# A change to a kernel

A Trainium2 kernel in raw Bass. Each change is traced through the code before it is run; then its result is given, and at the end why.

## The inputs

From the reference program:

~~~python
kernel_name = 'mk_vit_tower_d2_tok_img1024_r4_3082a7'
~~~

The reference program's inputs, by name, type and shape:

~~~text
x: float32 [64, 3, 128, 128]
L0_tok_W: float32 [768, 256]
L0_tok_b: float32 [256]
L0_attn_qkv_w: float32 [768, 256]
L0_attn_qkv_b: float32 [768]
L0_attn_r_w1: float32 [64, 256]
L0_attn_r_b1: float32 [64]
L0_attn_r_w2: float32 [16, 64]
L0_attn_r_b2: float32 [16]
L0_ffn_w_gate: float32 [8, 256]
L0_ffn_w1: float32 [8, 256, 128]
L0_ffn_w2: float32 [8, 128, 256]
L0_ffn_w3: float32 [8, 256, 128]
L0_ffn_sw1: float32 [256, 256]
L0_ffn_sw2: float32 [256, 256]
L0_ffn_sw3: float32 [256, 256]
L0_ffn_expert_bias: float32 [8]
L1_attn_W_attn: float32 [256, 768]
L1_attn_W_proj: float32 [256, 256]
L1_ffn_w_up: float32 [1024, 256]
L1_ffn_w_down: float32 [256, 1024]
~~~

## The kernel

This version passes the check below. Parts that the changes do not touch are left out, as marked.

~~~python
from contextlib import ExitStack
import numpy as np
import concourse.bass as bass
from concourse import mybir
ALU = mybir.AluOpType
ACT = mybir.ActivationFunctionType
AX = mybir.AxisListType
F32 = mybir.dt.float32
BF16 = mybir.dt.bfloat16
F16 = mybir.dt.float16
P = 128
SLOTS = 8
IMGS = 8
L = 64
TILES = 4
TOK = IMGS * L
E = 256
C = E // P
# ... lines 19 to 24 left out
HID = 128
FF = 1024
NF = FF // P
# ... lines 28 to 36 left out
def build(nc, x, tokW, tokb, wqkv, bqk, bv, rW1, rb1, rW2, rb2, gateW, eb, w1, w3, w2, s1, s3, s2,
          wat, wpr, wup, wdn, ident, par, sel, delta, rev64, cmask, ridx, iota64, rev8, out):
    with ExitStack() as ctx:
        def sb(name, shape, dt=F32):
            return ctx.enter_context(nc.sbuf_tensor(name, shape, dt))
        def sem(name):
            return ctx.enter_context(nc.semaphore(name))
        PS = ctx.enter_context(nc.psum_tensor("PS", [P, 8, 512], F32))
# ... lines 45 to 58 left out
        ident_s = sb("ident_s", [P, P]); identb = sb("identb", [P, P], BF16); identh = sb("identh", [P, P], F16)
# ... lines 60 to 75 left out
        xn1 = sb("xn1", [P, TILES, E]); xn2 = sb("xn2", [P, TILES, E])
# ... lines 77 to 97 left out
        NT = SLOTS * TILES
        CH = 2 * NT
        RB = CH // 4
# ... lines 101 to 107 left out
        cmp = sb("cmp", [P, NT])
        wt = sb("wt", [P, CH]); ei = sb("ei", [P, 2 * NT]); gg = sb("gg", [P, 2 * NT])
        code = sb("code", [P, CH + RB])
        cnt = sb("cnt", [P, NX]); off = sb("off", [P, NX])
        AC = [sb("AT", [P, 64]), sb("CT", [P, 64])]
        tabA = sb("tabA", [64, 2, HID], F16)
        one_hot = s1_h[:, :, :, :].rearrange("p k c n -> p (k c n)").rearrange("p (k e) -> p k e", k=RB)
        one_hot_T = w1_s[0:64, :, :, :].rearrange("p e c h -> p (e c h)")[:, NH * L:2 * NH * L].bitcast(F16)
        wz = wup_s[:, :, :].rearrange("p c n -> p (c n)")
        tz = wdn_s[:, :, :].rearrange("p f n -> p (f n)")
# ... lines 118 to 126 stand in the diff
        wdn_f = wdn_s[:, :, :].rearrange("p f n -> p (f n)")
        half_q = wqkv_h[:, :, :, :].rearrange("p h c n -> p (h c n)")[:, 0:C * FF]
        half_t = tokW_h[:, :, :, :].rearrange("p h k n -> p (h k n)")[:, 0:NF * E]
        wup_t, wdn_t = half_q, half_t
        wup_h = half_q.rearrange("p (c n) -> p c n", c=C)
        wdn_h = half_t.rearrange("p (f n) -> p f n", f=NF)
# ... lines 133 to 146 left out
        x1_hi, x1_lo = x1b[:, :, 0:TOK + L], x1b[:, :, TOK + L:2 * (TOK + L)]
# ... lines 148 to 154 left out
        lin = (u, late)
# ... lines 156 to 162 left out
        g_areas = (w3_s[:, :, :, :].rearrange("p e c h -> p (e c h)"),
                   w1_s[:, :, :, :].rearrange("p e c h -> p (e c h)")[:, 0:2 * TOK],
                   wqkv_h[:, :, :, :].rearrange("p h c n -> p (h c n)")[:, C * FF:C * FF + 2 * TOK].bitcast(F32),
                   tokW_h[:, :, :, :].rearrange("p h k n -> p (h k n)")[:, NF * E:NF * E + 2 * TOK].bitcast(F32))
        g32 = [area[:, k * TOK:(k + 1) * TOK] for area in g_areas for k in range(area.shape[1] // TOK)]
        def sems(names):
            return (sem(n) for n in names.split())
        a_mm, abs_mm, abs_ok, acc_mm, b_mm, bias_ok, Bk_mm = sems("a_mm abs_mm abs_ok acc_mm b_mm bias_ok Bk_mm")
        Bk_out, Bq_mm, Bq_out, Bs_mm, Bv_mm, Bv_out = sems("Bk_out Bq_mm Bq_out Bs_mm Bv_mm Bv_out")
# ... lines 172 to 181 stand in the diff
        pt_mm, pt_out, pv_mm, q_mm, q_out = sems("pt_mm pt_out pv_mm q_mm q_out")
        r4_step, r8_mm, r8_ok, racc_ok, rden_ok = sems("r4_step r8_mm r8_ok racc_ok rden_ok")
        relu_ok, rg_ok, rg_step, rl_mm, routed_step = sems("relu_ok rg_ok rg_step rl_mm routed_step")
        routed_zero, rsg1, rstd1_ok, rstd2_ok, rstd3_ok = sems("routed_zero rsg1 rstd1_ok rstd2_ok rstd3_ok")
        rstd4_ok, rt1, rt2, s_mm, selk_ok, setup_b = sems("rstd4_ok rt1 rt2 s_mm selk_ok setup_b")
        setup_v, sh_mm, weighted_ok = sems("setup_v sh_mm weighted_ok")
        silu_step, smax, ss_mm, stored = sems("silu_step smax ss_mm stored")
        tab_lo_ok, tab_mm, tab_ok, tab_t, tabT_ok, th_neg = sems("tab_lo_ok tab_mm tab_ok tab_t tabT_ok th_neg")
        th_ok, th_set, thr_ok, top_step, tz_ok, u_ok = sems("th_ok th_set thr_ok top_step tz_ok u_ok")
        up_mm, V2_zero, v_mm, v_out, ve1_mv, ve1_ok = sems("up_mm V2_zero v_mm v_out ve1_mv ve1_ok")
        ve1_st, ve2_mv, ve2_ok, ve2_st, ve3_mv, ve3_ok = sems("ve1_st ve2_mv ve2_ok ve2_st ve3_mv ve3_ok")
        ve3_st, ve4_mv, ve4_ok, ve4_st, wz_ok, x3T_a = sems("ve3_st ve4_mv ve4_ok ve4_st wz_ok x3T_a")
        x3T_mm, x3T_v, x4T_a, x4T_mm, x4T_v, x8_ok, xn1_ok = sems("x3T_mm x3T_v x4T_a x4T_mm x4T_v x8_ok xn1_ok")
        xn2_ok, xn3_ok, xn4_ok, xT1_a, xT1_mm, xT1_v = sems("xn2_ok xn3_ok xn4_ok xT1_a xT1_mm xT1_v")
        xT1_w, xT2_a, xT2_mm, xT2_v, Y_mm, y_out = sems("xT1_w xT2_a xT2_mm xT2_v Y_mm y_out")
        yT_out, z_mm = sems("yT_out z_mm")
        def first(g):
            return isinstance(g, int) and g == 0
# ... lines 200 to 202 left out
        def after(chain, n=1):
# ... lines 204 to 215 left out
        LAST = SLOTS - 1
# ... lines 217 to 245 left out
        def _(pe):
# ... lines 247 to 259 left out
            def transpose_chunk(g, c, xn, bank, ready, done):
                for t in range(TILES):
                    if c == 0:
                        pe.wait_ge(ready, TILES * g + t + 1)
                    m = pe.transpose(PS[:, bank, t * P:(t + 1) * P], xn[:, t, c * P:(c + 1) * P], ident_s[:, :])
                m.then_inc(done, 1)
# ... lines 266 to 378 left out
            def attend_second(g, turn):
                weights_T(g, 2, 0)
                weights_T(g, 2, 1)
                values(g, 2, 0)
                weights_T(g, 3, 0)
                values(g, 2, 1)
                weights_T(g, 3, 1)
                turn(0)
                values(g, 3, 0)
                values(g, 3, 1)
                turn(1)
# ... lines 390 to 395 left out
            def A4(g, last):
# ... lines 397 to 405 left out
                if not last:
                    pe.wait_ge(h1_out, g + 2)
# ... lines 408 to 417 left out
                for t in range(TILES):
                    rows_product(PS[:, 5 + t // 2, (t % 2) * E:(t % 2 + 1) * E], (hs_hi, hs_lo),
                                 slice(t * P, (t + 1) * P), s2_h, slice(0, E), C).then_inc(sh_mm, 1)
# ... lines 421 to 443 left out
            def routed_tables():
# ... lines 445 to 453 left out
                pe.transpose(PS[0:64, 4, 0:P], AC[0][:, :], ident_s[:, :]).then_inc(tab_t, 1)
            def routed_count():
                pe.wait_ge(Bv_out, 2)
# ... lines 457 to 468 stand in the diff
                count = in_reg(pe, i + 1)
                pe.wait_ge(setup_v, 1)
                pe.wait_ge(oh_ok, count)
                for k in range(RB):
# ... lines 473 to 481 stand in the diff
                                      one_hot_T[:, k * P:(k + 1) * P], tabA[:, part, :],
                                      start=(part == 0), stop=(part == 1))
# ... lines 484 to 489 stand in the diff
                                  start=(e == 0), stop=(e == NX - 1))
                m.then_inc(r8_mm, 1)
            def B1_qk(g, before):
# ... lines 493 to 498 stand in the diff
                        pe.wait_ge(h5_ok, TILES * (g - 2) + 2 * c + 2)
                    elif not first(g) and c == 0:
                        pe.wait_ge(h4_ok, 1)
                    proj_T(7 - c, wat_h, c * P, (x1_hi, x1_lo), Bq_mm)
            def B1_v(g, tiles):
                halves_ = (x1_hi, x1_lo)
                for t in tiles:
                    if t == 0:
                        pe.wait_ge(Bq_out, 2 * g + 2)
                    elif t == 2:
                        pe.wait_ge(Bk1_out, 2 * g + 2)
                    for j in (2 * t, 2 * t + 1):
                        for n, ((wi, xi), c) in enumerate((pa, c) for pa in PASSES for c in range(C)):
                            wv = wat_h[:, wi, c, 2 * E:3 * E].rearrange("p (h e d) -> p e h d", e=2, d=HD)
                            for e in range(2):
                                m = pe.matmul(PS[e * L:(e + 1) * L, (7, 5)[t // 2], (j % 4) * P:(j % 4 + 1) * P],
                                              halves_[xi][:, c, j * L:(j + 1) * L], wv[:, e, :, :],
                                              start=(n == 0), stop=(n == 3 * C - 1))
                    m.then_inc(Bv_mm, 1)
            def B2_scores(g, t):
                if t == 0:
                    pe.wait_ge(Bk_out, 2 * g + 2)
# ... lines 521 to 527 stand in the diff
                              skip_group_check=True)
                for b in range(2):
                    for c in range(C):
                        for i in range(4):
                            at, r = t * P + b * L, slice(32 * i, 32 * i + 32)
# ... lines 533 to 535 left out
                m.then_inc(Bs_mm, 1)
            def B2_values(g, pair, bank):
                for t in (2 * pair, 2 * pair + 1):
                    pe.wait_ge(f2_ok, TILES * g + t + 1)
# ... lines 540 to 555 left out
            def B3_up(g, nxt):
                pe.wait_ge(x4T_a, 2 * g + 2)
                pe.wait_ge(x4T_v, 2 * g + 2)
                for f in range(NF):
                    if f == 2 and nxt:
                        pe.wait_ge(Bv_out, 4 * g + 8)
                    if f >= 3:
                        pe.wait_ge(g_ok, NF * g + f - 2)
                    for k, (part, c) in enumerate((part, c) for part in (x4_hi, x4_lo) for c in range(C)):
# ... lines 565 to 572 stand in the diff
                    for i in range(4):
                        at = t * P + 32 * i
                        m = pe.matmul(PS[32 * i:32 * i + 32, 6, t * 64:(t + 1) * 64], G_hi[:, f, at:at + 32],
                                      G_both[:, f, :, at:at + 32], start=(f == 0 and t == 0), stop=(f == NF - 1),
                                      tile_position=(0, 32 * i), skip_group_check=True)
                if f == NF - 1:
                    m.then_inc(ss_mm, 1)
            def B3_down(g, tiles):
                for t in tiles:
                    if t == 2:
                        pe.wait_ge(msq_ok, TILES * g + TILES)
                    for k, (part, f) in enumerate((part, f) for part in (G_hi, G_lo) for f in range(NF)):
                        m = pe.matmul(PS[:, 7 - t // 2, (t % 2) * E:(t % 2 + 1) * E],
                                      part[:, f, t * P:(t + 1) * P], wdn_h[:, f, :],
                                      start=(k == 0), stop=(k == 2 * NF - 1))
                    m.then_inc(dn_mm, 1)
# ... lines 589 to 596 stand in the diff
                                          start=(f == 0 and part is G_hi), stop=(f == NF - 1 and part is G_lo))
                        if f == NF - 1:
                            m.then_inc(dn_mm, 1)
            def slot_B(g, prev, nxt, routed=None):
                B2_scores(g, 2)
                if not prev:
                    routed_count()
# ... lines 604 to 611 stand in the diff
                    pe.wait_ge(tabT_ok, 2)
# ... lines 613 to 648 stand in the diff
                    B2_scores(g + 1, 0)
                    B2_scores(g + 1, 1)
                B3_up(g, nxt)
            scores(LAST, 1)
            pe.wait_ge(abs_ok, 2)
            pe.wait_ge(h3_ok, 2 * LAST + 1)
            pe.matmul(PS[:, 4, 0:2], ones[:, :], sabs[:, :], start=True, stop=True).then_inc(abs_mm, 1)
# ... lines 656 to 663 stand in the diff
            turn2(LAST, True)
            A4(LAST, True)
            pe.wait_ge(h3_ok, 2 * SLOTS + 1)
            B1_v(0, range(TILES))
            B2_scores(0, 0)
# ... lines 669 to 675 stand in the diff
            slot_B(LAST, True, False)
            B3_down_last(LAST)
        @block.scalar
        def _(act):
            def a_A2(g, patches=lambda: None, last_x4=lambda: None):
                for c in range(C):
                    act.wait_ge(xT1_mm, 2 * g + c + 1)
                    act.activation(x1_hi[:, c, 0:TOK], PS[:, 5 - c, :], ACT.Copy).then_inc(xT1_a, 1)
# ... lines 684 to 688 left out
                act.wait_ge(h1_mm, g + 1)
                act.activation(h1T[:, :], PS[0:64, 4, :], ACT.Relu, bias=rb1_s[:, :], scale=1 / WS).then_inc(h1_out, 1)
# ... lines 691 to 714 left out
            def turns(g, pair):
                for t in (2 * pair, 2 * pair + 1):
                    for half in range(2):
                        act.wait_ge(pt_mm, 2 * (TILES * g + t) + half + 1)
# ... lines 719 to 721 left out
            def x4_high(g):
                for c in range(C):
                    act.wait_ge(xT2_mm, 2 * g + c + 1)
                    act.activation(x4_hi[:, c, :], PS[:, 6 + c, :], ACT.Copy).then_inc(xT2_a, 1)
            def a_A4(g):
# ... lines 727 to 730 left out
                for c in range(C):
                    act.wait_ge(hs_ok, 2 * g + c + 1)
                    act.activation(hs_hi[:, c, :], hs[:, c * TOK:(c + 1) * TOK], ACT.Copy).then_inc(hs_high, 1)
            def high_weights(n0, n1):
                for w, hi, lo in splits[n0:n1]:
                    act.activation(hi, w, ACT.Copy, scale=WS).then_inc(high_w, 1)
            def high_patches(g):
# ... lines 738 to 740 left out
                for k in range(2):
                    ks = slice(k * KP // 2, (k + 1) * KP // 2)
                    act.activation(p_hi[:, ks, :], patch[:, ks, :], ACT.Copy).then_inc(p_hi_ok, 1)
# ... lines 744 to 764 left out
            def routed_tables():
                for n in range(2):
                    act.wait_ge(tab_mm, n + 1)
                    act.activation(AC[n][:, :], PS[:, 4 + 2 * n, 0:64], ACT.Copy).then_inc(tabT_ok, 1)
                act.wait_ge(tab_t, 1)
                act.activation(tabA[:, 0, :], PS[0:64, 4, 0:P], ACT.Copy).then_inc(tab_ok, 1)
            def one_hot_turned(g):
                act.wait_ge(ohT_mm, g)
                act.activation(one_hot_T, PH[0:64, :], ACT.Copy).then_inc(ohT_ok, 1)
            def routed_tanh(g, k):
                cols = slice(k * RB * HID // 2, (k + 1) * RB * HID // 2)
                act.wait_ge(wz_ok, 2 * g - 1 + k)
                act.activation(tz[:, cols], wz[:, cols], ACT.Tanh, scale=0.5).then_inc(tz_ok, 1)
# ... lines 778 to 784 stand in the diff
                    act.activation(kB[:, 1, :, e, :], PS[:, 5, :].rearrange("p (j q) -> p j q", q=L), ACT.Copy,
                                   scale=par_s[:, 2 + e:3 + e]).then_inc(Bk1_out, 1)
            def a_B1_q(g):
                for c in range(C):
                    act.wait_ge(Bq_mm, 2 * g + c + 1)
                    act.activation(qT[:, c, :], PS[:, 7 - c, :], ACT.Copy, scale=1 / WS).then_inc(Bq_out, 1)
            def a_B1_v(g, half):
                act.wait_ge(Bv_mm, TILES * g + 2 * half + 2)
                for e in range(2):
                    r = slice(e * L, (e + 1) * L)
                    act.activation(V2[r, 2 * half:2 * half + 2, :, :, e, :].rearrange("p t b h d -> p (t b) h d"),
                                   PS[r, (7, 5)[half], :].rearrange("p (j h d) -> p j h d", j=4, d=HD),
                                   ACT.Copy, scale=1 / WS).then_inc(Bv_out, 1)
            def relus(g, t):
                hb = (t % 2) * 256
                if not (first(g) and t < 2):
                    act.wait_ge(f2_ok, TILES * g + t - 1)
                act.wait_ge(Bs_mm, TILES * g + 2 * (t // 2) + 2)
                act.activation(relu_s[t % 2][:, :], PS[:, 0:4, hb:hb + 256], ACT.Relu).then_inc(relu_ok, 1)
            def lins(g, t):
                hb = (t % 2) * 256
                act.activation(lin[t % 2][:, :], PS[:, 0:4, hb:hb + 256], ACT.Relu, scale=-0.01).then_inc(lin_ok, 1)
# ... lines 807 to 810 left out
            def g_high(g, f):
                act.wait_ge(g_ok, NF * g + f + 1)
                act.activation(G_hi[:, f, :], g32[f], ACT.Copy).then_inc(gh_out, 1)
# ... lines 814 to 827 stand in the diff
            def slot_B(g, prev, nxt, routed=None):
                for t in (2, 3):
                    relus(g, t)
                    quads(g, t)
# ... lines 832 to 850 stand in the diff
                for c in range(C):
                    act.wait_ge(x4T_mm, 2 * g + c + 1)
                    act.activation(x4_hi[:, c, :], PS[:, 6 + c, :], ACT.Copy).then_inc(x4T_a, 1)
# ... lines 854 to 869 left out
            a_B1_v(0, 1)
# ... lines 871 to 880 stand in the diff
            slot_B(LAST, True, False)
        @block.gpsimd
        def _(pool):
# ... lines 884 to 915 left out
            def slot_B(g, prev, nxt, routed=None):
                if nxt:
                    p_rstd(ve3_ok, g + 2, ve, rstd, rstd3_ok)
                if prev:
# ... lines 920 to 930 stand in the diff
            slot_B(LAST, True, False)
            p_rg(LAST)
        @block.vector
        def _(dve):
            for buf, v in ((mhalf, -0.5), (phalf, 0.5), (ones, 1.0), (rW2_s, 0.0), (vbuf, 0.0)):
                dve.memset(buf[:], v).then_inc(setup_v, 1)
# ... lines 937 to 942 left out
            def setup_A():
# ... lines 944 to 951 left out
                dve.scalar_tensor_tensor(out=bv_h[32:64, :], in0=bv_s[32:64, :], scalar=WS, in1=bv_h[32:64, :],
                                         op0=ALU.mult, op1=ALU.subtract).then_inc(setup_v, 1)
# ... lines 954 to 960 left out
            def low_weights(n0, n1):
                for n, (w, hi, lo) in list(enumerate(splits))[n0:n1]:
                    dve.wait_ge(high_w, n + 1)
                    dve.scalar_tensor_tensor(out=lo, in0=w, scalar=WS, in1=hi, op0=ALU.mult, op1=ALU.subtract)\
                       .then_inc(low_w, 1)
# ... lines 966 to 971 stand in the diff
                dve.tensor_scalar(nthr[:, :], PS[:, 4, 0:2], -0.5 / (E * FF), None, ALU.mult).then_inc(th_set, 1)
                dve.wait_ge(th_set, 2)
                for n, (w, ternary) in enumerate(((wup_f, wup_t), (wdn_f, wdn_t))):
                    dve.tensor_scalar(spare[:, n, :], w, nthr[:, n:n + 1], None, ALU.is_lt).then_inc(th_neg, 1)
                    dve.wait_ge(th_neg, n + 1)
                    dve.scalar_tensor_tensor(out=ternary, in0=w, scalar=thr[:, n:n + 1], in1=spare[:, n, :],
                                             op0=ALU.is_gt, op1=ALU.subtract).then_inc(thr_ok, 1)
            def stats(g, st_, mv_, ve_, in_st, in_mv, in_ve, tiles=range(TILES)):
# ... lines 980 to 988 left out
                dve.tensor_scalar(ve_[:, ts], mv_[:, ts, 1], EPS, None, ALU.add).then_inc(in_ve, 1)
            def normalize(g, xn, mv_, scale, done, tiles=range(TILES)):
                for t in tiles:
                    dve.tensor_scalar(xn[:, t, :], H[:, TILES * g + t, :], mv_[:, t, 0:1], scale[:, t:t + 1],
                                      ALU.subtract, ALU.mult).then_inc(done, 1)
            def embed_h(g, p):
                dve.wait_ge(embed_mm, TILES * g + 2 * p + 2)
                at = TILES * g + 2 * p
                dve.scalar_tensor_tensor(out=H[:, bass.ds(at, 2), :], scalar=1 / WS,
                                         in0=PS[:, (7, 4)[p], :].rearrange("p (t n) -> p t n", t=2),
                                         in1=tokb_s[:, :].unsqueeze(1).broadcast_to([P, 2, E]),
                                         op0=ALU.mult, op1=ALU.add).then_inc(embed_out, 1)
# ... lines 1001 to 1015 left out
            def router_sigmoid(g):
                dve.wait_ge(rt1, g + 1)
                dve.tensor_scalar(sg1[:, :], t1[:, :], 0.5, 0.5, ALU.mult, ALU.add).then_inc(rsg1, 1)
            def top_keys(g, last_x4):
                dve.wait_ge(rt2, g + 1)
                dve.tensor_scalar(wk[0][:, :], t2[:, :], 0.5, 0.5, ALU.mult, ALU.add).then_inc(top_step, 1)
# ... lines 1022 to 1179 left out
            def expert_choice(between):
# ... lines 1181 to 1195 left out
                for a in range(4):
                    for b in range(a + 1, 4):
# ... lines 1198 to 1201 left out
                        dve.tensor_tensor(wins[:, :, b], wins[:, :, b], cmp[:, :], ALU.subtract).then_inc(routed_step, 1)
# ... lines 1203 to 1205 left out
                dve.tensor_scalar(gd[:, :, :], gk[:, :, :], -1.0, BIG, ALU.add, ALU.mult).then_inc(routed_step, 1)
                dve.wait_ge(routed_step, after("routed"))
                m4 = rs["m"][:, :].rearrange("p (t g x) -> p t g x", g=4, x=2)
                for xx in range(2):
                    dve.tensor_tensor(m4[:, :, :, xx], s4[:, :, :, xx], gk[:, :, :], ALU.mult).then_inc(routed_step, 1)
                    dve.wait_ge(routed_step, after("routed"))
                    dve.tensor_tensor(m4[:, :, :, xx], m4[:, :, :, xx], gd[:, :, :], ALU.add).then_inc(routed_step, 1)
                    dve.wait_ge(routed_step, after("routed"))
                for k, (src, oh, mxk, ck) in enumerate((("m", "oh1", "m1", "c1"), ("b", "oh2", "m2", "c2"))):
# ... lines 1215 to 1224 left out
                    if k == 0:
                        dve.scalar_tensor_tensor(out=rs["b"][:, :], in0=rs[oh][:, :], scalar=-BIG,
                                                 in1=rs["m"][:, :], op0=ALU.mult, op1=ALU.add).then_inc(routed_step, 1)
# ... lines 1228 to 1234 left out
                    dve.tensor_reduce(wt[:, cols], r3["a"], AX.X, ALU.add).then_inc(routed_step, 1)
# ... lines 1236 to 1238 left out
                dve.tensor_tensor(rs["a"][:, :], rs["oh1"][:, :], rs["oh2"][:, :], ALU.add).then_inc(routed_step, 1)
                dve.wait_ge(routed_step, after("routed"))
                dve.tensor_reduce(cnt[:, :], rs["a"][:, :].rearrange("p (t e) -> p e t", e=NX), AX.X, ALU.add)\
                   .then_inc(cnt_ok, 1)
            def row_codes():
# ... lines 1244 to 1246 left out
                for e in range(1, NX):
                    dve.tensor_tensor(off[:, e:e + 1], off[:, e:e + 1], off[:, e - 1:e], ALU.add).then_inc(routed_step, 1)
# ... lines 1249 to 1251 left out
                for e in range(1, NX - 1):
                    dve.scalar_tensor_tensor(out=gg[:, :], in0=ridx_s[:, :], scalar=off[:, e:e + 1],
                                             in1=gg[:, :], op0=ALU.is_ge, op1=ALU.add).then_inc(routed_step, 1)
                    dve.wait_ge(routed_step, after("routed"))
                dve.scalar_tensor_tensor(out=code[:, 0:CH], in0=gg[:, :], scalar=float(NX), in1=ei[:, :],
# ... lines 1257 to 1273 stand in the diff
            def half_batch(k):
                return wz[:, k * RB * HID // 2:(k + 1) * RB * HID // 2].rearrange("p (k n) -> p k n", n=HID)
            def gates_in(g, halves=range(2)):
                for k in halves:
                    dve.wait_ge(z_mm, 2 * g - 1 + k)
                    z = PS[:, 2 - 2 * k:4 - 2 * k, :].rearrange("p b (k n) -> p (b k) n", n=HID)
                    dve.tensor_tensor(half_batch(k), z, weighted(k, g), ALU.mult).then_inc(wz_ok, 1)
            def silus(g):
                for k in range(2):
                    cols = slice(k * RB * HID // 2, (k + 1) * RB * HID // 2)
                    dve.wait_ge(tz_ok, 2 * g - 1 + k)
# ... lines 1285 to 1297 stand in the diff
                dve.tensor_tensor(H[0:NX, TILES * LAST, :], H[0:NX, TILES * LAST, :], PS[0:NX, 1, 0:E], ALU.add)\
                   .then_inc(r8_ok, 1)
# ... lines 1300 to 1303 left out
            def v_B1(g):
                dve.wait_ge(Bk_mm, 2 * g + 1)
                for e in range(2):
                    dve.tensor_scalar(kB[:, 0, :, e, :], PS[:, 4, :].rearrange("p (j q) -> p j q", q=L),
                                      par_s[:, 2 + e:3 + e], None, ALU.mult).then_inc(Bk_out, 1)
# ... lines 1309 to 1318 stand in the diff
                    dve.wait_ge(quad_ok, 2 * g + t - 1)
                dve.scalar_tensor_tensor(out=relu_s[t % 2][:, :], in0=lin[t % 2][:, :], scalar=1.0,
                                         in1=relu_s[t % 2][:, :], op0=ALU.add,
                                         op1=ALU.add).then_inc(f0_ok, 1)
                dve.wait_ge(f0_ok, TILES * g + t + 1)
                if not (first(g) and t < 2):
                    dve.wait_ge(Y_mm, TILES * g + t - 1)
                dve.scalar_tensor_tensor(out=F[:, t % 2, :], in0=lin[t % 2][:, :], scalar=1.0,
                                         in1=relu_s[t % 2][:, :], op0=ALU.is_le, op1=ALU.mult).then_inc(f2_ok, 1)
            def v_quads(g, t):
# ... lines 1329 to 1334 stand in the diff
                                  PS[:, bank, :].rearrange("p (c n) -> p c n", c=C), 1e-3, None, ALU.mult)\
                   .then_inc(yT_out, 1)
            def projected(g, pair, bank):
                dve.wait_ge(pr_mm, 2 * g + pair + 1)
                rows2 = H[:, bass.ds(TILES * g + 2 * pair, 2), :]
                dve.tensor_tensor(rows2, rows2, PS[:, bank, :].rearrange("p (t n) -> p t n", t=2), ALU.add)\
                   .then_inc(h4_ok, 1)
            def stats4(g, pair):
                tiles = range(2 * pair, 2 * pair + 2)
                ts = slice(2 * pair, 2 * pair + 2)
                count = in_reg(dve, 2 * g + pair + 1)
                dve.wait_ge(setup_v, 1)
                dve.wait_ge(h4_ok, count)
                stats(g, st2, mv2, vr[:, 0, :], ve4_st, ve4_mv, ve4_ok, tiles)
                dve.tensor_copy(vr[:, 1, ts], mv2[:, ts, 1]).then_inc(ve4_ok, 1)
            def norm4(g, pair):
                tiles = range(2 * pair, 2 * pair + 2)
                ts = slice(2 * pair, 2 * pair + 2)
                dve.wait_ge(rstd4_ok, 2 * g + pair + 1)
                n = 8 * g + 4 * pair
                dve.tensor_tensor(rr[:, ts], rq[:, 1, ts], rq[:, 0, ts], ALU.mult).then_inc(r4_step, 1)
                dve.wait_ge(r4_step, n + 1)
                dve.tensor_scalar(rr[:, ts], rr[:, ts], 1e-8, None, ALU.add).then_inc(r4_step, 1)
                dve.wait_ge(r4_step, n + 2)
                dve.reciprocal(rr[:, ts], rr[:, ts]).then_inc(r4_step, 1)
                dve.wait_ge(r4_step, n + 3)
                dve.tensor_tensor(r4[:, ts], rr[:, ts], rq[:, 0, ts], ALU.mult).then_inc(r4_step, 1)
                dve.wait_ge(r4_step, n + 4)
                normalize(g, xn2, mv2, r4, xn4_ok, tiles)
# ... lines 1364 to 1368 left out
            def g_parts(g, f0, f1):
                for f in range(f0, f1):
                    dve.wait_ge(gh_out, NF * g + f + 1)
                    dve.tensor_tensor(G_lo[:, f, :], g32[f], G_hi[:, f, :], ALU.subtract)\
                       .then_inc(gl_out, 1)
            def mean_squares(g):
                dve.wait_ge(diag_ok, 2)
                for t in range(TILES):
                    dve.wait_ge(ss_mm, g + 1)
                    dve.tensor_tensor_reduce(diag_out[:, t, :], PS[:, 6, t * 64:(t + 1) * 64], diag,
                                             1.0 / FF, 0.0, ALU.mult, ALU.add, msq[:, t:t + 1]).then_inc(msq_ok, 1)
            def one_over_rms(g):
                dve.wait_ge(rg_ok, g + 1)
                dve.tensor_scalar(rge[:, :], rg[:, :], 1e-8, None, ALU.add).then_inc(rg_step, 1)
                dve.wait_ge(rg_step, 2 * g + 1)
                dve.reciprocal(rgi[:, :], rge[:, :]).then_inc(rg_step, 1)
            def ffn_out(g, last=False):
                dve.wait_ge(rg_step, 2 * g + 2)
                for t in range(TILES):
                    dve.wait_ge(dn_mm, TILES * g + 2 * (t // 2) + 2)
                    at = TILES * g + t
                    rows = PS[:, t, 0:E] if last else PS[:, 7 - t // 2, (t % 2) * E:(t % 2 + 1) * E]
                    dve.scalar_tensor_tensor(out=H[:, at, :], in0=rows, scalar=rgi[:, t:t + 1], in1=H[:, at, :],
                                             op0=ALU.mult, op1=ALU.add).then_inc(h5_ok, 1)
            def stats3(g):
                stats(g, st, mv, ve, ve3_st, ve3_mv, ve3_ok)
# ... lines 1395 to 1448 stand in the diff
            attend(LAST, 1)
            soft(LAST, 3)
# ... lines 1451 to 1467 left out
            expert_logits()
            v_shared(LAST)
# ... lines 1470 to 1475 stand in the diff
            dve.wait_ge(tab_ok, 1)
# ... lines 1477 to 1483 stand in the diff
            slot_B(LAST, True, False)
            mean_squares(LAST)
            one_over_rms(LAST)
            ffn_out(LAST, last=True)
# ... lines 1488 to 1541 left out
~~~

## The check

Each version is built for the chip and then run in the instruction-level simulator with its race detector on. The run must end, and the outputs must be finite and agree with the reference within bounds. A version can fail by a data race, a semaphore race, a deadlock, NaN or inf, wrong values, a read of memory that it has not written, or a refusal by the build. The simulator fills memory that was never written with NaN and refuses most reads of bytes that still belong to an earlier tile.

## Change 1, to the kernel above

~~~diff
--- before.py
+++ after.py
@@ -118,9 +118,10 @@
         one_hot_w = tz[:, 0:RB * 64].rearrange("p (k e) -> p k e", k=RB)
         wz_k = wz.rearrange("p (k n) -> p k n", k=RB)
         PH = PS[:, 0:2, :].rearrange("p b n -> p (b n)").bitcast(F16)
-        racc = sb("racc", [P, 64]); gT = sb("gT", [P, 64])
+        racc = sb("racc", [P, HID]); fold = sb("fold", [P, 64]); gT = sb("gT", [P, 64])
         UP_BANKS = (4, 7, 5)
-        GRAM_LAG = 4
+        X3_BANKS = (2, 3)
+        FIRST_BANKS = (4, 3)
         TURN_BANKS = ((4, 5), (4, 5), (0, 1), (2, 3))
         spare = work[:, 0:NF, :].rearrange("p (n k) t -> p n (k t)", n=2)
         wup_f = wup_s[:, :, :].rearrange("p c n -> p (c n)")
@@ -172,10 +173,10 @@
         diag_ok, quad_ok = sems("diag_ok quad_ok")
         cnt_mm, cnt_ok, dn_mm, embed_mm, embed_out, f0_ok = sems("cnt_mm cnt_ok dn_mm embed_mm embed_out f0_ok")
         f2_ok, g_ok, gate_mm, gex_ok, gh_out, gl_ok = sems("f2_ok g_ok gate_mm gex_ok gh_out gl_ok")
-        gl_out, gT_ok, h1_mm, h1_out, h2_ok, quadv_ok = sems("gl_out gT_ok h1_mm h1_out h2_ok quadv_ok")
+        gl_out, gT_mm, gT_ok, h1_mm, h1_out, h2_ok, quadv_ok = sems("gl_out gT_mm gT_ok h1_mm h1_out h2_ok quadv_ok")
         h3_ok, h4_ok, h5_ok, high_w, hs_ok, hs_split, k_mm = sems("h3_ok h4_ok h5_ok high_w hs_ok hs_split k_mm")
         k_out, keep_ok, lg_ok, lin_ok, loaded_A, loaded_B = sems("k_out keep_ok lg_ok lin_ok loaded_A loaded_B")
-        hs_high = sem("hs_high")
+        hs_high, linv_ok = sem("hs_high"), sem("linv_ok")
         loaded_embed, loaded_experts, loaded_wat, low_w = sems("loaded_embed loaded_experts loaded_wat low_w")
         mb_ok, msq_ok, oh_ok, ohT_mm, ohT_ok, Bk1_out = sems("mb_ok msq_ok oh_ok ohT_mm ohT_ok Bk1_out")
         p_exp, p_hi_ok, p_lo_ok, p_sub, patch_in, pr_mm = sems("p_exp p_hi_ok p_lo_ok p_sub patch_in pr_mm")
@@ -457,12 +458,12 @@
                 pe.wait_ge(cnt_ok, 1)
                 pe.matmul(PS[:, 7, 0:NX], ones[:, :], cnt[:, :], start=True, stop=True).then_inc(cnt_mm, 1)
             def routed_sums(g):
-                i = g - 1
-                pe.wait_ge(lin_ok, TILES * g + TILES)
-                pe.wait_ge(weighted_ok, i + 1)
+                pe.wait_ge(lin_ok, 3 * g + 3)
+                pe.wait_ge(weighted_ok, g - 1)
                 for k in range(RB):
-                    m = pe.matmul(PS[:, 2, 0:64], wz_k[:, k, :], one_hot_w[:, k, :],
-                                  start=(k == 0), stop=(k == RB - 1))
+                    half = slice(64 * (k % 2), 64 * (k % 2) + 64)
+                    m = pe.matmul(PS[half, 2, 0:HID], one_hot_w[:, k, :], wz_k[:, k, :],
+                                  start=(k < 2), stop=(k >= RB - 2))
                 m.then_inc(acc_mm, 1)
             def routed_turn(g):
                 i = g - 1
@@ -473,9 +474,8 @@
                     m = pe.transpose(PH[0:64, k * P:(k + 1) * P], one_hot[:, k, :], identh[:, :])
                 m.then_inc(ohT_mm, 1)
             def routed_gates(g):
-                i = g - 1
-                pe.wait_ge(racc_ok, i + 2)
-                pe.wait_ge(ohT_ok, i + 1)
+                pe.wait_ge(racc_ok, g)
+                pe.wait_ge(ohT_ok, g)
                 for k in range(RB):
                     for part in range(2):
                         m = pe.matmul(PS[:, (2, 3, 0, 1)[k // 4], (k % 4) * P:(k % 4 + 1) * P],
@@ -484,6 +484,8 @@
                     if k == RB // 2 - 1 or k == RB - 1:
                         m.then_inc(z_mm, 1)
             def routed_out():
+                pe.wait_ge(racc_ok, LAST - 2)
+                pe.matmul(PS[:, 0, 0:64], racc[:, :], fold[:, :], start=True, stop=True).then_inc(gT_mm, 1)
                 pe.wait_ge(gT_ok, 1)
                 for e in range(NX):
                     m = pe.matmul(PS[0:NX, 1, 0:E], gT[:, e * NX:(e + 1) * NX], w2_s[:, e, :],
@@ -493,6 +495,8 @@
                 pe.wait_ge(x3T_a, 2 * g + 2)
                 pe.wait_ge(x3T_v, 2 * g + 2)
                 for c in range(C):
+                    if not first(g) and c == 1:
+                        pe.wait_ge(h4_ok, 2 * g - 1)
                     proj_T(4 + c, wat_h, E + c * P, (x1_hi, x1_lo), Bk_mm)
                 for c in range(C):
                     if before:
@@ -521,7 +525,8 @@
                     pe.wait_ge(Bk1_out, 2 * g + 2)
                     pe.wait_ge(Bq_out, 2 * g + 2)
                 elif t == 2:
-                    pe.wait_ge(lin_ok, TILES * g + 2)
+                    pe.wait_ge(lin_ok, 3 * g + 1)
+                    pe.wait_ge(linv_ok, g + 1)
                 hb = (t % 2) * 256
                 for i in range(4):
                     pe.matmul(PS[:, i, hb:hb + 256], identb[:, :], cmaskb[:, :, :], start=True, stop=False,
@@ -565,8 +570,6 @@
                         m = pe.matmul(PS[:, UP_BANKS[f % 3], :], wup_h[:, c, f * P:(f + 1) * P], part[:, c, :],
                                       start=(k == 0), stop=(k == 2 * C - 1))
                     m.then_inc(up_mm, 1)
-                    if f >= GRAM_LAG:
-                        gram(g, f - GRAM_LAG)
             def gram(g, f):
                 pe.wait_ge(gl_out, NF * g + f + 1)
                 for t in range(TILES):
@@ -589,8 +592,7 @@
             def B3_down_last(g):
                 for f in range(NF):
                     pe.wait_ge(gl_out, NF * g + f + 1)
-                    if f >= NF - GRAM_LAG:
-                        gram(g, f)
+                    gram(g, f)
                     for t in range(TILES):
                         for part in (G_hi, G_lo):
                             m = pe.matmul(PS[:, t, 0:E], part[:, f, t * P:(t + 1) * P], wdn_h[:, f, :],
@@ -604,8 +606,9 @@
                 B2_scores(g, 3)
                 if prev:
                     pe.wait_ge(g_ok, NF * g)
-                    for f in range(NF - GRAM_LAG, NF):
+                    for f in range(NF):
                         gram(g - 1, f)
+                    B3_down(g - 1, (0, 1))
                 else:
                     pe.wait_ge(Bv_out, 4 * g + 4)
                     pe.wait_ge(tab_ok, 1)
@@ -613,36 +616,37 @@
                     pe.wait_ge(tab_lo_ok, 1)
                     pe.wait_ge(racc_ok, 1)
                 B2_values(g, 0, 4)
-                if prev:
-                    B3_down(g - 1, (0, 1))
+                if nxt:
+                    pe.wait_ge(lin_ok, 3 * g + 3)
+                    for c in range(C):
+                        transpose_chunk(g + 1, c, xn1, X3_BANKS[c], xn3_ok, x3T_mm)
                 B2_proj(g, 0, 5)
                 if prev:
                     B3_down(g - 1, (2, 3))
-                if nxt:
-                    transpose_chunk(g + 1, 0, xn1, 4, xn3_ok, x3T_mm)
-                    pe.wait_ge(h4_ok, 2 * g + 1)
-                    transpose_chunk(g + 1, 1, xn1, 5, xn3_ok, x3T_mm)
-                if routed:
+                if routed in ("first", "batch"):
+                    routed_turn(g)
+                if nxt:
+                    B1_qk(g + 1, prev)
+                if routed in ("batch", "last"):
                     routed_sums(g)
-                if routed == "batch":
-                    routed_turn(g)
-                if nxt:
-                    B1_qk(g + 1, prev)
+                if nxt:
                     pe.wait_ge(Bk_out, 2 * g + 4)
                 B2_values(g, 1, 4)
+                if nxt:
+                    B1_v(g + 1, (0,))
                 B2_proj(g, 1, 4)
-                if routed == "batch":
+                if routed in ("first", "batch"):
                     routed_gates(g)
                 elif routed:
                     routed_out()
                 if nxt:
-                    B1_v(g + 1, range(TILES))
+                    B1_v(g + 1, range(1, TILES))
                     pe.wait_ge(Bv_out, 4 * g + 6)
                 else:
                     pe.wait_ge(h5_ok, TILES * g)
                 transpose_in(g, xn2, 6, xn4_ok, x4T_mm)
                 if nxt:
-                    if routed == "batch":
+                    if routed in ("first", "batch"):
                         pe.wait_ge(wz_ok, 2 * g)
                     elif routed:
                         pe.wait_ge(r8_ok, 1)
@@ -656,8 +660,8 @@
             pe.wait_ge(th_set, 2)
             attend_first(LAST, False)
             pe.wait_ge(pt_out, 2 * (TILES * LAST + 2))
-            attend_second(LAST, lambda c: transpose_chunk(0, c, xn1, 4 + c, xn3_ok, x3T_mm))
-            pe.wait_ge(setup_b, 3)
+            attend_second(LAST, lambda c: transpose_chunk(0, c, xn1, FIRST_BANKS[c], xn3_ok, x3T_mm))
+            pe.wait_ge(setup_b, 4)
             pe.wait_ge(low_w, len(splits))
             pe.wait_ge(y_out, TILES * SLOTS)
             B1_qk(0, False)
@@ -669,7 +673,8 @@
             B2_scores(0, 1)
             routed_tables()
             slot_B(0, False, True)
-            with pe.Fori(1, LAST - 2) as i:
+            slot_B(1, True, True, routed="first")
+            with pe.Fori(2, LAST - 2) as i:
                 slot_B(i, True, True, routed="batch")
             slot_B(LAST - 2, True, True, routed="last")
             slot_B(LAST - 1, True, True)
@@ -778,7 +783,8 @@
             def a_B1_x(g):
                 for c in range(C):
                     act.wait_ge(x3T_mm, 2 * g + c + 1)
-                    act.activation(x1_hi[:, c, 0:TOK], PS[:, 4 + c, :], ACT.Copy).then_inc(x3T_a, 1)
+                    bank = (FIRST_BANKS if first(g) else X3_BANKS)[c]
+                    act.activation(x1_hi[:, c, 0:TOK], PS[:, bank, :], ACT.Copy).then_inc(x3T_a, 1)
             def a_B1_k(g):
                 act.wait_ge(Bk_mm, 2 * g + 2)
                 for e in range(2):
@@ -814,14 +820,14 @@
             def a_B3(g, nxt):
                 if nxt:
                     relus(g + 1, 0)
-                    relus(g + 1, 1)
                 for f in range(NF):
                     act.wait_ge(up_mm, NF * g + f + 1)
                     if f == 0 and not first(g):
                         act.wait_ge(gl_out, NF * g)
                     act.activation(g32[f], PS[:, UP_BANKS[f % 3], :], ACT.Gelu).then_inc(g_ok, 1)
-                    if f < 2 and nxt:
-                        lins(g + 1, f)
+                    if f == 0 and nxt:
+                        relus(g + 1, 1)
+                        lins(g + 1, 0)
                     if f > 0:
                         g_high(g, f - 1)
                 g_high(g, NF - 1)
@@ -832,19 +838,19 @@
                     lins(g, t)
                 if nxt:
                     a_B1_x(g + 1)
-                if routed == "batch":
+                if routed in ("first", "batch"):
                     one_hot_turned(g)
                 if nxt:
                     a_B1_k(g + 1)
                     a_B1_q(g + 1)
                 if nxt:
                     a_B1_v(g + 1, 0)
-                if routed == "batch":
+                if routed in ("first", "batch"):
                     routed_tanh(g, 0)
                 a_B3_x(g)
                 if nxt:
                     a_B1_v(g + 1, 1)
-                if routed == "batch":
+                if routed in ("first", "batch"):
                     routed_tanh(g, 1)
                 a_B3(g, nxt)
             def a_B3_x(g):
@@ -871,10 +877,10 @@
             relus(0, 0)
             relus(0, 1)
             lins(0, 0)
-            lins(0, 1)
             routed_tables()
             slot_B(0, False, True)
-            with act.Fori(1, LAST - 2) as i:
+            slot_B(1, True, True, routed="first")
+            with act.Fori(2, LAST - 2) as i:
                 slot_B(i, True, True, routed="batch")
             slot_B(LAST - 2, True, True, routed="last")
             slot_B(LAST - 1, True, True)
@@ -920,11 +926,9 @@
                     p_rg(g - 1)
                 p_ln4(g, 0)
                 p_ln4(g, 1)
-            pool.wait_ge(cnt_ok, 1)
-            for buf in (wz, tz):
-                pool.memset(buf, 0.0).then_inc(routed_zero, 1)
             slot_B(0, False, True)
-            with pool.Fori(1, LAST - 2) as i:
+            slot_B(1, True, True, routed="first")
+            with pool.Fori(2, LAST - 2) as i:
                 slot_B(i, True, True, routed="batch")
             slot_B(LAST - 2, True, True, routed="last")
             slot_B(LAST - 1, True, True)
@@ -966,6 +970,7 @@
             def setup_B():
                 dve.tensor_copy(identb[:, :], ident_s[:, :]).then_inc(setup_b, 1)
                 dve.tensor_copy(identh[:, :], ident_s[:, :]).then_inc(setup_b, 1)
+                dve.tensor_tensor(fold[:, :], ident_s[:, 0:64], ident_s[:, 64:P], ALU.add).then_inc(setup_b, 1)
                 dve.tensor_copy(cmaskb[:, :, :], cmask_s[:, :, :]).then_inc(setup_b, 1)
                 dve.wait_ge(abs_mm, 1)
                 dve.tensor_scalar(thr[:, :], PS[:, 4, 0:2], 0.5 / (E * FF), None, ALU.mult).then_inc(th_set, 1)
@@ -1257,17 +1262,15 @@
                                          op0=ALU.mult, op1=ALU.add).then_inc(routed_step, 1)
                 dve.wait_ge(routed_step, after("routed"))
                 dve.memset(code[:, CH:CH + RB], 0.0).then_inc(routed_zero, 1)
-                dve.wait_ge(routed_zero, 3)
                 dve.memset(racc[:, :], 0.0).then_inc(racc_ok, 1)
-                dve.memset(cmp[:, 0:1], 0.0).then_inc(weighted_ok, 1)
             def one_hots(g):
                 dve.tensor_tensor(one_hot, iota_s[:, :].unsqueeze(1).broadcast_to([P, RB, 64]),
                                   code[:, bass.ds(RB * g, RB)].unsqueeze(2).broadcast_to([P, RB, 64]),
                                   ALU.is_equal).then_inc(oh_ok, 1)
             def sums_in(g):
-                dve.wait_ge(acc_mm, g)
-                dve.wait_ge(racc_ok, g)
-                dve.tensor_tensor(racc[:, :], racc[:, :], PS[:, 2, 0:64], ALU.add).then_inc(racc_ok, 1)
+                dve.wait_ge(acc_mm, g - 1)
+                dve.wait_ge(racc_ok, g - 1)
+                dve.tensor_tensor(racc[:, :], racc[:, :], PS[:, 2, 0:HID], ALU.add).then_inc(racc_ok, 1)
             def weighted(k, g):
                 return wt[:, bass.ds(RB * (g - 1) + k * RB // 2, RB // 2)].unsqueeze(2)\
                     .broadcast_to([P, RB // 2, HID])
@@ -1285,13 +1288,13 @@
                     dve.scalar_tensor_tensor(out=wz[:, cols], in0=tz[:, cols], scalar=1.0, in1=wz[:, cols],
                                              op0=ALU.add, op1=ALU.mult).then_inc(silu_step, 1)
             def weighted_hots(g):
-                dve.wait_ge(silu_step, 2 * g)
-                dve.tensor_tensor(one_hot_w, one_hot, wt[:, bass.ds(RB * (g - 1), RB)].unsqueeze(2)
+                dve.wait_ge(silu_step, 2 * g - 2)
+                dve.tensor_tensor(one_hot_w, one_hot, wt[:, bass.ds(RB * (g - 2), RB)].unsqueeze(2)
                                   .broadcast_to([P, RB, 64]), ALU.mult).then_inc(weighted_ok, 1)
             def gated_sums():
-                dve.wait_ge(racc_ok, LAST - 1)
+                dve.wait_ge(gT_mm, 1)
                 dve.wait_ge(tabT_ok, 2)
-                dve.scalar_tensor_tensor(out=gT[:, :], in0=racc[:, :], scalar=0.5, in1=AC[1][:, :], op0=ALU.mult,
+                dve.scalar_tensor_tensor(out=gT[:, :], in0=PS[:, 0, 0:64], scalar=0.5, in1=AC[1][:, :], op0=ALU.mult,
                                          op1=ALU.mult).then_inc(gT_ok, 1)
             def routed_rows_in():
                 dve.wait_ge(r8_mm, 1)
@@ -1309,10 +1312,14 @@
             def v_x3T(g):
                 for c in range(C):
                     dve.wait_ge(x3T_a, 2 * g + c + 1)
-                    dve.tensor_tensor(x1_lo[:, c, 0:TOK], PS[:, 4 + c, :], x1_hi[:, c, 0:TOK], ALU.subtract)\
+                    bank = (FIRST_BANKS if first(g) else X3_BANKS)[c]
+                    dve.tensor_tensor(x1_lo[:, c, 0:TOK], PS[:, bank, :], x1_hi[:, c, 0:TOK], ALU.subtract)\
                        .then_inc(x3T_v, 1)
             def poly(g, t):
-                dve.wait_ge(lin_ok, TILES * g + t + 1)
+                if t == 1:
+                    dve.wait_ge(linv_ok, g + 1)
+                else:
+                    dve.wait_ge(lin_ok, 3 * g + max(t, 1))
                 if t < 2:
                     dve.wait_ge(quadv_ok, 2 * g + t + 1)
                 else:
@@ -1329,6 +1336,12 @@
                 dve.wait_ge(relu_ok, TILES * g + t + 1)
                 v = relu_s[t % 2][:, :]
                 dve.tensor_tensor(v, v, v, ALU.mult).then_inc(quadv_ok, 1)
+            def v_lin(g):
+                if not first(g):
+                    dve.wait_ge(f2_ok, TILES * g)
+                dve.wait_ge(Bs_mm, TILES * g + 2)
+                dve.tensor_scalar(lin[1][:, :].rearrange("p (i n) -> p i n", i=4), PS[:, 0:4, 256:512], 0.0, -0.01,
+                                  ALU.min, ALU.mult).then_inc(linv_ok, 1)
             def turned(g, pair, bank):
                 dve.wait_ge(Y_mm, TILES * g + 2 * pair + 2)
                 dve.tensor_scalar(xT2[:, :, pair * 2 * P:(pair + 1) * 2 * P],
@@ -1395,54 +1408,57 @@
             def slot_B(g, prev, nxt, routed=None):
                 if nxt:
                     stats3(g + 1)
-                if routed == "batch":
-                    one_hots(g - 1)
                 if prev:
                     mean_squares(g - 1)
                 turned(g, 0, 4)
                 if nxt:
                     norm3(g + 1)
-                poly(g, 2)
+                if routed in ("batch", "last"):
+                    weighted_hots(g)
+                projected(g, 0, 5)
+                if routed == "batch":
+                    dve.wait_ge(weighted_ok, g - 1)
+                if routed in ("first", "batch"):
+                    one_hots(g - 1)
                 if prev:
                     one_over_rms(g - 1)
-                projected(g, 0, 5)
-                poly(g, 3)
-                stats4(g, 0)
                 if nxt:
                     v_x3T(g + 1)
-                norm4(g, 0)
                 if prev:
                     ffn_out(g - 1)
-                if routed:
+                poly(g, 2)
+                poly(g, 3)
+                if nxt:
+                    v_B1(g + 1)
+                stats4(g, 0)
+                turned(g, 1, 4)
+                if routed in ("batch", "last"):
                     sums_in(g)
+                norm4(g, 0)
+                projected(g, 1, 4)
+                stats4(g, 1)
                 if routed == "last":
                     gated_sums()
-                if nxt:
-                    v_B1(g + 1)
-                turned(g, 1, 4)
-                projected(g, 1, 4)
-                stats4(g, 1)
-                if routed == "batch":
+                if routed in ("first", "batch"):
                     gates_in(g, (0,))
                 norm4(g, 1)
-                if routed == "batch":
+                if routed in ("first", "batch"):
                     gates_in(g, (1,))
                 elif routed:
                     routed_rows_in()
                 v_x4T(g)
-                if routed == "batch":
+                if routed in ("first", "batch"):
                     silus(g)
-                    weighted_hots(g)
                 if nxt:
                     v_quads(g + 1, 0)
                     v_quads(g + 1, 1)
-                g_parts(g, 0, 2)
+                    v_lin(g + 1)
+                g_parts(g, 0, 4)
                 if nxt:
                     poly(g + 1, 0)
-                g_parts(g, 2, 4)
+                g_parts(g, 4, NF)
                 if nxt:
                     poly(g + 1, 1)
-                g_parts(g, 4, NF)
             setup_B()
             attend(LAST, 0)
             soft(LAST, 2)
@@ -1470,6 +1486,7 @@
             def first_polys():
                 v_quads(0, 0)
                 v_quads(0, 1)
+                v_lin(0)
                 poly(0, 0)
                 poly(0, 1)
             expert_choice(first_polys)
@@ -1477,7 +1494,8 @@
             dve.tensor_tensor(tabA[:, 1, :], PS[0:64, 4, 0:P], tabA[:, 0, :], ALU.subtract).then_inc(tab_lo_ok, 1)
             row_codes()
             slot_B(0, False, True)
-            with dve.Fori(1, LAST - 2) as i:
+            slot_B(1, True, True, routed="first")
+            with dve.Fori(2, LAST - 2) as i:
                 slot_B(i, True, True, routed="batch")
             slot_B(LAST - 2, True, True, routed="last")
             slot_B(LAST - 1, True, True)
~~~

### Trace

1. Hunks in order.
- `racc` grows to [P, HID]; new `fold` [P, 64], `X3_BANKS` (2, 3), `FIRST_BANKS` (4, 3); new semaphores `gT_mm`, `linv_ok`.
- PE `routed_sums`: operands swapped, output `PS[half, 2, 0:HID]`, `lin_ok` 3g+3, `weighted_ok` g-1. `routed_gates`: `racc_ok` g. `routed_out`: fold matmul into bank 0 after `racc_ok` LAST-2.
- `B1_qk`: `h4_ok` 2g-1 before bank 5. `B2_scores`: `lin_ok` 3g+1, `linv_ok` g+1.
- `gram` (bank 6) leaves `B3_up`; all eight run in `slot_B` or `B3_down_last`.
- PE `slot_B` reordered; x3T goes to banks 2/3; `setup_b` 4; slot 1 peeled as "first" on four engines.
- ACT: x3T bank choice; `lins(·,1)` removed; `relus(g+1,1)` moved behind the first Gelu.
- POOL: `wz`/`tz` memsets removed.
- DVE: `fold` written; two `row_codes` lines removed; `sums_in`, `weighted_hots`, `gated_sums`, `poly` recounted; new `v_lin` reads `PS[:, 0:4, 256:512]`; `slot_B` reordered.

2. Counts, LAST = 7: slots 0, 1 first, 2 to 4 batch, 5 last, 6, 7.
- `lin_ok`: `lins(0,0)` gives 1; slot g adds t=2, 3 (3g+2, 3g+3), then `lins(g+1,0)` gives 3g+4. `poly` waits 3g+1, 3g+2, 3g+3 for t = 0, 2, 3, which matches.
- `linv_ok`: `v_lin(g)` gives g+1.
- `weighted_ok`, `acc_mm`: g-1 at slots 2 to 5. `silu_step` after slot g-1 is 2g-2.
- `racc_ok`: memset 1, `sums_in(g)` gives g. `routed_gates(1)` needs 1, slot 2 needs 2, slot 4 needs 4. `routed_out` needs 5, given by `sums_in(5)`.
- `setup_b`: four printed increments for a wait of 4.
Every changed count is reachable.

3. Do the halves in bank 2 clear each other? `start=(k < 2)` opens partitions 0-63 at k=0 and 64-127 at k=1. The Trainium skill, "PSUM — Partial Sum Buffer", states that a first matmul clears bits over the bank only on the quadrants it writes. The groups are independent. `fold` is I64 stacked on I64, so `racc.T @ fold` adds the halves and returns [HID, 64], the former layout; both operands are fp32 SBUF, and `fold` is covered by `setup_b` 4.

4. Removed memsets. `routed_sums` now first runs at slot 2, after `gates_in(1)`/`silus(1)` wrote `wz` and `weighted_hots(2)` wrote `one_hot_w`. `weighted_hots(g)` comes before `one_hots(g-1)`, so it sees batch g-2, matching `RB * (g - 2)`; `dve.wait_ge(weighted_ok, g - 1)` guards the overwrite. No zero fill is read any more.

5. x3T in banks 2/3. PE waits `lin_ok` 3g+3, the last ACT read of the scores for t=3. `routed_sums` rewrites bank 2 after `B1_qk` waited `x3T_a`, `x3T_v` 2g+4. The prologue bank 3 follows `values(g, 3, 1)`; `values` and the readers of bank 3 there are left out.

6. New reader of banks 0 to 3. `v_lin(g+1)` reads `PS[:, 0:4, 256:512]` on DVE, all 128 partitions. ACT's `lins(g+1, 0)` reads `PS[:, 0:4, 0:256]`: same banks, same quadrants. Before the change DVE never read the scores here. The same PSUM page states that any two engines on one bank and quadrant collide, ScalarE read against VectorE read included, at disjoint columns too. Does a semaphore order the two?

7. Slot 0, ACT `a_B3(0)`: `relus(1,0)` (`relu_ok` 5), wait `up_mm` 1, Gelu, `relus(1,1)` (`relu_ok` 6), `lins(1,0)` (`lin_ok` 4). `lins` carries no wait. DVE: `v_quads(1,0)` waits `relu_ok` 5, `v_quads(1,1)` waits 6, then `v_lin(1)` waits
`dve.wait_ge(f2_ok, TILES * g)` = 4 and `dve.wait_ge(Bs_mm, TILES * g + 2)` = 6.
So `v_lin(1)` is after both relus, but its first `lin_ok` wait comes later, in `poly(1,0)` (4). ACT never waits on `linv_ok`. Both `lins(1,0)` and `v_lin(1)` are released behind `relus(1,1)` with no edge between them; only the duration of `v_quads(1,1)` separates them. Slot 3 (`relu_ok` 18, `lin_ok` 13, `linv_ok` 5) and slot 6 (30, 22, 8) have the same shape. The prologue comes earlier still: `lins(0, 0)` after `relus(0, 1)` on ACT, `v_lin(0)` after `v_quads(0, 1)` on DVE, and `poly(0,0)` waits `lin_ok` 1 only afterwards. The pair is unordered on every slot: a PSUM bank conflict. Part of `expert_choice` is left out, but `first_polys` itself holds no `lin_ok` wait before `v_lin`.

8. `lin[1]` writes. `v_lin(g)` waits `f2_ok` 4g, the last reader `poly(g-1,3)`. ACT's `lins(g,3)` follows `relus(g,3)`, which waits `f2_ok` 4g+2, after `poly(g,1)`. min(x,0)·(-0.01) equals Relu(-0.01x). That buffer is ordered and correct.

9. Gram and down projection. `gram(g-1, 0)` now starts bank 6 after `B3_up(g-1)`, whose `x4T_a`/`x4T_v` waits end the earlier readers. `B3_down(g-1,(0,1))` writes bank 7 after `g_ok` 8g, the last Gelu. Tiles 2, 3 keep `msq_ok`. In `B3_down_last`, bank 6 follows `B3_up(7)` likewise.

10. Banks 4 and 5. K chunk 1 waits `h4_ok` 2g+1 of slot g, the `projected(g,0,5)` read. K chunk 0 in bank 4 follows `B2_proj(g,0,5)`, whose body is left out; x3T used bank 4 after it before. `B1_v(g+1,(0,))` waits `Bq_out` 2g+4 for bank 7.

11. Bank 0 fold at slot 5. PE has passed `lin_ok` 18, and no `routed_turn` runs in that slot. `gated_sums` reads after `gT_mm`; `B2_scores(6,0)` follows `r8_ok`, which follows `gT_ok`. Ordered throughout.

12. Deadlock in the new order? DVE `turned(g,0)` needs `B2_values(g,0)`, needing `f2_ok` 4g+2 from the previous slot. ACT `relus(g,2)` needs 4g+1, `relus(g,3)` 4g+2, so `lin_ok` 3g+3 arrives without `poly(g,2)`. `routed_turn` needs `one_hots`, after `projected(g,0)`, which PE issued earlier. `B2_values(g,1)` needs `poly(g,3)` and `v_B1`, both behind `ffn_out(g-1)`, whose `dn_mm` is already raised. `routed_gates` needs `sums_in`, behind `turned(g,1)`, issued earlier. `gated_sums` follows `projected(5,1)`, and PE issues `B2_proj(5,1)` before `routed_out`. No cycle appears.

13. `B1_v(g+1,(0,))` increments `Bv_mm` early, but ACT reads V only at 4g+6. `V2` is rewritten by `a_B1_v(g+1,0)` after tile 1, which follows `B2_values(g,1)` in matmul order. `routed_sums(g)` reads `wz` and `one_hot_w` before `routed_gates` raises `z_mm`, which gates the next writes.

14. Space. The growth is 256 B for `racc` and 256 B for `fold` per partition; the total cannot be formed from the printed lines.

15. Weighing. Counts, values and deadlock checks close. One fault stands on the printed lines: DVE `v_lin` and ACT `lins(·, 0)` read banks 0 to 3 with no semaphore between them, first in the prologue and then on each slot. It is structural on every schedule. The doubt is that both accesses are reads of disjoint columns, so the outcome depends on the detector counting that pair as a bank conflict, as the hardware rule does. The forecast is a data race at `v_lin(0)` against `lins(0, 0)`.

Verdict before the run: it fails with a data race (chance of passing: 36 in 100).

### Result

The version failed with a data race.

~~~text
PsumBankConflict: PSUM bank conflict (core 0): DVE READ(PS) and the earlier Activation READ(PS) both use PSUM bank 0, partitions 0-31, and nothing orders them: the earlier instruction is Activation instruction #304 and engine DVE is only synchronized with Activation instructions through #303.
Prior Instruction I-5802 : ACT Activation out=[dt.float32@u_set:[[1024, 128], [1, 1024]]] in=[dt.float32@PS_set:[[4096, 128], [512, 4], [1, 256]], 0, -0.01, 0] func=ActivationFunctionType.Relu  update:S[lin_ok]++1
Current Instruction I-7256 : DVE TensorScalarPtr wait:S[Bs_mm]>=2 out=[dt.float32@late_set:[[1024, 128], [1, 1024]]] in=[dt.float32@PS_set+256:[[4096, 128], [512, 4], [1, 256]], 0, -0.01] op0=AluOpType.min reverse0=False op1=AluOpType.mult reverse1=False apply_transpose=False is_tensor_scalar_addr=False is_scalar_tensor_tensor=False is_tensor_tensor_scan=False negate_second_output=False  update:S[linv_ok]++1
~~~

## Trying a fix

Steps 6, 7 and 15 found this. The DVE read of `PS_set+256` that increments `linv_ok` is `v_lin(0)`. The earlier Activation instruction #304 increments `lin_ok` and is `lins(0, 0)`. DVE is synchronized only through #303, so bank 0, partitions 0-31, is unordered.

~~~diff
--- before.py
+++ after.py
@@ -1340,4 +1340,5 @@
                 if not first(g):
                     dve.wait_ge(f2_ok, TILES * g)
+                dve.wait_ge(lin_ok, 3 * g + 1)
                 dve.wait_ge(Bs_mm, TILES * g + 2)
                 dve.tensor_scalar(lin[1][:, :].rearrange("p (i n) -> p i n", i=4), PS[:, 0:4, 256:512], 0.0, -0.01,
~~~

`lins(g, 0)` brings `lin_ok` to 3g+1, so the new wait puts `v_lin(g)` behind that read in the prologue and in slots 0 to 6. The next ACT reads of banks 0 to 3 follow scores that wait for `linv_ok`, so they stay ordered. `lins(g, 0)` needs nothing that DVE does after `v_lin(g)`, so no cycle appears. The main risk is a second fault hidden so far, in the reordered slots, the left-out bodies or the prologue's bank 3. Chance of passing: 77 in 100.

The patched version passed the check.

The run confirms the repair in the simulator; the patched version was not run on a chip. The patch cures the fault: `v_lin(g)` now waits for `lin_ok` 3g+1, which only `lins(g, 0)` completes. It gives up just the overlap of the two reads on shared banks, which was the conflict, and keeps the whole change. The other hunks passed together, so none is proven alone. The printed lines show no second place to mend.

## Why change 1 failed

The rule that decides the case stands in the Trainium skill, "PSUM — Partial Sum Buffer": two engines may not use one bank and quadrant at once, reads at disjoint columns included. That page reports status 1004 and wrong read data on trn2 when such reads overlap. Before the change both `lins` ran on ACT, so these reads were on one engine and the rule between two engines did not apply to them.

The trace in hindsight. Steps 6 and 7 decided it. The counts of step 7 for slots 3 and 6 recount correctly (4g+6, 3g+4, g+2). Its words "The pair is unordered on every slot" are shown by the message only for the prologue pair; slots 0 to 6 follow from the printed waits. Slot 7 issues neither instruction, so "every slot" there and "each slot" in step 15 are one slot too wide. The message settles the doubt of step 15: a read against a read at disjoint columns counts as a conflict. Steps 5, 7, 10 and 14 rested on left-out lines. The message settles step 7; the patched version changes only `v_lin`, so the check found no fault at steps 5, 10 and 14.

To carry over. When a PSUM evacuation is split between ScalarE and VectorE, list every access of the other engine to the same banks and quadrants, reads at other columns included, and find a semaphore wait that orders each pair; a wait on the producing matmul alone does not.
